# A change to a kernel

A Trainium2 kernel in Tile for eight cores. Each change is traced through the code before it is run; then its result is given, and at the end why.

## The inputs

From the reference program:

~~~python
kernel_name = 'mk_early_fusion_d1_tok_img1024_r4_9833e4'
~~~

The reference program's inputs, by name, type and shape, before any split over the cores:

~~~text
x: bfloat16 [32, 3, 96, 96]
txt: bfloat16 [32, 32, 256]
L0_tok_W: bfloat16 [768, 256]
L0_tok_b: bfloat16 [256]
L0_tok_cls_token: bfloat16 [1, 1, 256]
L0_tok_pos_embedding: bfloat16 [1, 37, 256]
L0_tok_gamma: bfloat16 [256]
L0_tok_beta: bfloat16 [256]
L0_attn_Wq: bfloat16 [256, 1024]
L0_attn_Wk: bfloat16 [256, 1024]
L0_attn_Wv: bfloat16 [256, 1024]
L0_attn_Wo: bfloat16 [1024, 256]
L0_attn_rel_bias_table: bfloat16 [32, 16]
L0_ffn_gate_w: bfloat16 [256, 8]
L0_ffn_Wu: bfloat16 [8, 256, 64]
L0_ffn_Wv: bfloat16 [8, 256, 64]
L0_ffn_Wo: bfloat16 [8, 64, 256]
~~~

## The kernel

This version passes the check below.

~~~python
import math
import ml_dtypes
import numpy as np
import concourse.bass as bass
import concourse.tile as tile
from concourse import mybir
from concourse.replica_groups import get_cc_xor_peer_info
BF = mybir.dt.bfloat16
FH = mybir.dt.float16
F32 = mybir.dt.float32
ACT = mybir.ActivationFunctionType
ALU = mybir.AluOpType
AX = mybir.AxisListType
NB = 4
SI = 37
ST = 32
S = SI + ST
E = 256
H = 16
def input_shard_spec():
    cores = ("core_a", "core_b", "hbm")
    return {"x": (cores, None, None, None), "txt": (cores, None, None)}
def _bucket_onehot():
    rel = np.arange(-(S - 1), S)
    nb, max_exact, max_distance = 16, 8, 128
    out = (rel > 0).astype(np.int32) * nb
    rp = np.abs(rel)
    safe = np.maximum(rp, 1).astype(np.float32)
    large = max_exact + (
        np.log(safe / np.float32(max_exact)).astype(np.float32)
        / np.float32(math.log(max_distance / max_exact))
        * np.float32(nb - max_exact)
    ).astype(np.int32)
    large = np.minimum(large, nb - 1)
    bucket = out + np.where(rp < max_exact, rp, large)
    return (np.arange(32)[:, None] == bucket[None, :]).astype(np.float32)
C_ID = 0
C_TOK = 128
C_IOTA = C_TOK + 2 * SI
CA_W = C_IOTA + 8
def _constants():
    a = np.zeros((128, CA_W), np.float32)
    a[:, C_ID : C_ID + 128] = np.eye(128)
    for b in range(2):
        o = C_TOK + b * SI
        for i in range(SI):
            a[i, o + i] = 1.0
        a[SI, o] = 1.0
        a[SI + 1, o + 1 : o + SI] = 1.0
    a[:, C_IOTA : C_IOTA + 8] = np.arange(8)
    c = np.zeros((32, 2 * S), np.float32)
    c[:, : 2 * S - 1] = _bucket_onehot()
    return [m.astype(ml_dtypes.bfloat16) for m in (a, c)]
def kernel(tc, ins, outs):
    nc = tc.nc
    out = outs[0]
    x, txt = ins["x"], ins["txt"]
    cadram, chdram = [
        nc.inline_tensor(m, name=f"kconst{i}") for i, m in enumerate(_constants())
    ]
    ddram = nc.dram_tensor("relbias", [H, 2 * S], BF)
    import contextlib
    ET = mybir.EngineType
    NP = 4
    with contextlib.ExitStack() as es:
        sb = es.enter_context(tc.sbuf_pool(name="sb", bufs=1))
        wk = es.enter_context(tc.sbuf_pool(name="wk", bufs=4))
        pp = es.enter_context(tc.psum_pool(name="pp", bufs=1))
        wide = contextlib.ExitStack()
        pw = [wide.enter_context(tc.psum_pool(name="pw", bufs=1))]
        es.enter_context(
            tc.manual_schedule(engines={ET.PE, ET.Activation, ET.DVE, ET.SP, ET.Pool})
        )
        N0 = 2 * SI
        TN = [N0, N0, 128]
        C0 = [0, N0, 2 * N0]
        order = (2, 0, 1)
        def big(dtype=F32):
            shape = [128, 2, 512] if dtype == F32 else [128, 2, 1024]
            return pw[0].tile(shape, dtype, name="big", tag="big", bufs=2)
        def one(tag, dtype=F32):
            shape = [128, 512] if dtype == F32 else [128, 1024]
            return pp.tile(shape, dtype, name=tag, tag=tag, bufs=1)
        def accum():
            return [one("ac0"), one("ac1")]
        def banks(p):
            return p if isinstance(p, list) else [p[:, 0, :], p[:, 1, :]]
        nc.scalar.preload_act_table_set("natural_log_exp_and_others")
        XS = sb.tile([72, 1536], BF, name="XS")
        nc.sync.dma_start(
            out=XS[:], in_=x[:, :, :, :].rearrange("b c (h i) w -> (b c h) (i w)", h=6)
        )
        HT_ = sb.tile([128, E], BF, name="HT_")
        nc.scalar.dma_start(out=HT_[:], in_=txt[:, :, :].rearrange("b s e -> (b s) e"))
        def wload(name, src, k, eng=None):
            t = sb.tile([128, k, src.shape[-1]], BF, name=name)
            (eng or nc.sync).dma_start(out=t[:], in_=src.rearrange("(k p) e -> p k e", p=128))
            return t
        CA = sb.tile([128, CA_W], BF, name="CA")
        nc.sync.dma_start(out=CA[:], in_=cadram[:, :])
        TW = wload("TW", ins["L0_tok_W"][:, :], 6, nc.scalar)
        ADD = sb.tile([SI + 2, E], BF, name="ADD")
        nc.sync.dma_start(out=ADD[0:SI, :], in_=ins["L0_tok_pos_embedding"][0, :, :])
        CH = sb.tile([32, 2 * S], BF, name="CH")
        nc.scalar.dma_start(out=CH[:], in_=chdram[:, :])
        nc.sync.dma_start(out=ADD[SI : SI + 1, :], in_=ins["L0_tok_cls_token"][0, :, :])
        nc.sync.dma_start(out=ADD[SI + 1 : SI + 2, :], in_=ins["L0_tok_b"][:].unsqueeze(0))
        TAB = sb.tile([32, H], BF, name="TAB")
        nc.sync.dma_start(out=TAB[:], in_=ins["L0_attn_rel_bias_table"][:, :])
        WQ = wload("WQ", ins["L0_attn_Wq"][:, :], 2)
        WV = wload("WV", ins["L0_attn_Wv"][:, :], 2)
        WK = wload("WK", ins["L0_attn_Wk"][:, :], 2)
        PTs = [[sb.tile([128, NB, SI], BF, name=f"PT{ih}{c}") for c in range(3)] for ih in range(2)]
        for ih in range(2):
            for c in range(3):
                nc.gpsimd.memset(PTs[ih][c][:, :, 0:1], 0.0)
        GAM = sb.tile([2 * SI, E], BF, name="GAM")
        nc.gpsimd.dma_start(out=GAM[:], in_=ins["L0_tok_gamma"][:].unsqueeze(0).to_broadcast([2 * SI, E]))
        BET = sb.tile([2 * SI, E], BF, name="BET")
        nc.gpsimd.dma_start(out=BET[:], in_=ins["L0_tok_beta"][:].unsqueeze(0).to_broadcast([2 * SI, E]))
        ident = CA[:, C_ID : C_ID + 128]
        ZW = sb.tile([128, 512], BF, name="ZW")
        nc.vector.memset(ZW[:], 0.0)
        def warm(n, dst, cols=512):
            for _ in range(n):
                nc.tensor.matmul(dst[:, 0:cols], lhsT=ZW[:, 0:128], rhs=ZW[:, 0:cols], start=True, stop=True)
        warm(6, one("pc"))
        EPS = sb.tile([128, 1], F32, name="EPS")
        nc.vector.memset(EPS[:], 1e-5)
        ONES = sb.tile([128, 128], BF, name="ONES")
        nc.vector.memset(ONES[:], 1.0)
        ONS = sb.tile([S, S], BF, name="ONS")
        nc.gpsimd.memset(ONS[:], 1.0)
        EB = sb.tile([S, H, S], BF, name="EB")
        PB = sb.tile([128, NP, 2, NB * S], BF, name="PB")
        V = sb.tile([128, NB, 1024], FH, name="V")
        nc.gpsimd.memset(V[64:128], 0.0)
        nc.gpsimd.memset(PB[64:128], 0.0)
        V8 = sb.tile([128, 3, 8], F32, name="V8")
        nc.gpsimd.memset(V8[:], 0.0)
        I8 = sb.tile([128, 3, 8], mybir.dt.uint32, name="I8")
        nc.gpsimd.memset(I8[:], 0)
        XR = []
        for ih in range(2):
            xr = sb.tile([72, 6, 8, 16], BF, name=f"XR{ih}")
            src = XS[:].rearrange("p (i w j) -> p w i j", i=16, w=6)[:, :, ih * 8 : ih * 8 + 8, :]
            nc.vector.tensor_copy(out=xr[:], in_=src)
            XR.append(xr)
        pts = [big(BF), big(BF)]
        for ih in range(2):
            for wp in range(6):
                nc.tensor.transpose(
                    pts[ih][:, 0, wp * 72 : (wp + 1) * 72], XR[ih][:, wp].rearrange("p i j -> p (i j)"),
                    ident[0:72, 0:72],
                )
        def patch_evac(ih, c, eng):
            dst = PTs[ih][c][:, :, 1:SI].rearrange("p b (h w) -> p b h w", h=6)
            src = pts[ih][:, 0, 0:432].rearrange("p (w b c h) -> p c b h w", w=6, c=3, b=NB)[:, c]
            if eng == 0:
                nc.vector.tensor_copy(out=dst, in_=src)
            else:
                nc.scalar.copy(dst, src)
        def rstd(dst, var):
            nc.scalar.activation(dst, var, ACT.Ln, bias=EPS[0 : dst.shape[0], :])
            nc.scalar.activation(dst, dst, ACT.Exp, scale=-0.5)
        def bn(src, n):
            st = wk.tile([128, 6], F32, name="st")
            nc.vector.bn_stats(out=st[0:n, :], in_=src)
            return st
        def aggr(st, n):
            mv = wk.tile([128, 2], F32, name="mv")
            nc.vector.bn_aggr(out=mv[0:n, :], in_=st[0:n, :])
            rs = wk.tile([128, 1], F32, name="rs")
            rstd(rs[0:n, :], mv[0:n, 1:2])
            return mv, rs
        def normed(src, n, mv, rs):
            hn = wk.tile([128, E], FH, name="hn")
            nc.vector.tensor_scalar(
                out=hn[0:n, :], in0=src, scalar1=mv[0:n, 0:1], scalar2=rs[0:n, :], op0=ALU.subtract, op1=ALU.mult
            )
            return hn
        stT = bn(HT_[:], 128)
        mvT = wk.tile([128, 2], F32, name="mv")
        nc.vector.bn_aggr(out=mvT[:], in_=stT[:])
        rsT = wk.tile([128, 1], F32, name="rs")
        warm(2, one("pd"))
        for c in range(3):
            patch_evac(0, c, 0)
            patch_evac(1, c, 1)
        rstd(rsT[:], mvT[:, 1:2])
        I16 = sb.tile([128, 128], FH, name="I16")
        nc.vector.tensor_copy(out=I16[:], in_=ident)
        ident16 = I16[:]
        CN = sb.tile([128, 128], BF, name="CN")
        nc.gpsimd.memset(CN[:], -1.0 / E)
        CC = sb.tile([128, 128], BF, name="CC")
        nc.gpsimd.tensor_scalar(out=CC[:], in0=ident, scalar1=-1.0 / E, scalar2=None, op0=ALU.add)
        IH = sb.tile([128, 128], FH, name="IH")
        nc.gpsimd.tensor_scalar(out=IH[:], in0=ident, scalar1=0.5, scalar2=None, op0=ALU.mult)
        hnT = normed(HT_[:], 128, mvT, rsT)
        MXT = sb.tile([32, 1], F32, name="MXT")
        OKT = sb.tile([128, 1], BF, name="OKT")
        OKR = sb.tile([128, 1], BF, name="OKR")
        nc.vector.memset(OKT[:], 1.0)
        nc.vector.memset(OKR[:], 1.0)
        nc.vector.tensor_reduce(out=MXT[:], in_=TAB[:], axis=AX.X, op=ALU.max, apply_absolute_value=True)
        nc.vector.tensor_single_scalar(out=OKT[0:32, :], in_=MXT[:], scalar=23.0, op=ALU.is_le)
        ph = []
        def embed(t):
            p = one("pc") if t == 0 else one("ac0")
            ph.append(p[0:N0, 0:E])
            for i, (c, ih) in enumerate([(0, 0), (0, 1), (1, 0), (1, 1), (2, 0), (2, 1)]):
                nc.tensor.matmul(
                    ph[t], lhsT=PTs[ih][c][:].rearrange("p b t -> p (b t)")[:, N0 * t : N0 * (t + 1)],
                    rhs=TW[:, 2 * c + ih, :], start=(i == 0), stop=False,
                )
            nc.tensor.matmul(
                ph[t], lhsT=CA[0 : SI + 2, C_TOK : C_TOK + N0], rhs=ADD[:, :], start=False, stop=True
            )
        HNI = sb.tile([128, 2, NB * SI], FH, name="HNI")
        HNT = sb.tile([128, 2, 128], FH, name="HNT")
        embed(0)
        ptT = one("pd", FH)
        for k in range(2):
            nc.tensor.transpose(ptT[:, k * 128 : (k + 1) * 128], hnT[:, k * 128 : (k + 1) * 128], ident16)
        nc.scalar.copy(HNT[:].rearrange("p k s -> p (k s)"), ptT[:, 0:256])
        embed(1)
        pb = one("pd")
        nc.tensor.matmul(pb[0:H, 0 : 2 * S], lhsT=TAB[:, :], rhs=CH[:, :], start=True, stop=True)
        DB = sb.tile([H, 2 * S], BF, name="DB")
        def hankel():
            nc.sync.dma_start(out=ddram[:, :], in_=DB[:])
            src = ddram[:, 0:S]
            nc.sync.dma_start(out=EB[:], in_=bass.AP(src.tensor, src.offset, [[1, S], [2 * S, H], [1, S]]))
        QT = sb.tile([128, 8, NB * S], FH, name="QT")
        KT = sb.tile([128, 8, NB * S], FH, name="KT")
        def seq_cols(dst, j0, nj, s0, s1):
            return dst[:, j0 : j0 + nj, :].rearrange("p j (b s) -> p j b s", b=NB)[:, :, :, s0:s1]
        def qk_text(W, js=range(8), p=None):
            p = p or big()
            for j in js:
                for k in range(2):
                    nc.tensor.matmul(
                        p[:, j // 4, (j % 4) * 128 : (j % 4 + 1) * 128],
                        lhsT=W[:, k, j * 128 : (j + 1) * 128], rhs=HNT[:, k, :],
                        start=(k == 0), stop=(k == 1), skip_group_check=True,
                    )
            return p
        def rev(ap, s0, s1):
            hi = S - 1 - s0
            lo = S - 1 - s1
            return ap[:, :, :, hi:lo:-1] if lo >= 0 else ap[:, :, :, hi::-1]
        def qk_dst(dst, j0, nj, s0, s1):
            if dst is KT:
                return seq_cols(dst, j0, nj, s0, s1)
            return rev(dst[:, j0 : j0 + nj, :].rearrange("p j (b s) -> p j b s", b=NB), s0, s1)
        def qk_text_evac(p, dst, half):
            src = p[:, half, :].rearrange("p (j b s) -> p j b s", j=4, b=NB)
            nc.scalar.copy(qk_dst(dst, 4 * half, 4, SI, S), src)
        VP = [sb.tile([128, 1024], FH, name=f"VP{t}") for t in range(3)]
        def project_v(t, g, p):
            n = TN[t]
            for k in range(2):
                lhs = HNT[:, k, :] if t == 2 else HNI[:, k, N0 * t : N0 * (t + 1)]
                nc.tensor.matmul(
                    p[0:n, :], lhsT=lhs, rhs=WV[:, k, g * 512 : (g + 1) * 512], start=(k == 0), stop=(k == 1),
                )
            return p
        def evac_v(t, g, p, on_act):
            n = TN[t]
            dst = VP[t][0:n, g * 512 : (g + 1) * 512]
            if on_act:
                nc.scalar.copy(dst, p[0:n, :])
            else:
                nc.vector.tensor_copy(out=dst, in_=p[0:n, :])
        def place_v(t, g0=0, g1=2):
            nb, n, r0 = (4, 32, SI) if t == 2 else (2, SI, 0)
            c = slice(g0 * 512, g1 * 512)
            for bb in range(nb):
                b = bb if t == 2 else 2 * t + bb
                eng = nc.gpsimd if bb % 2 else nc.sync
                eng.dma_start(out=V[r0 : r0 + n, b, c], in_=VP[t][n * bb : n * bb + n, c])
        pq = qk_text(WQ)
        pvT = [one("ac1"), one("ac0")]
        HI = sb.tile([N0, 2, E], FH, name="HI")
        hi = [HI[:, t, :] for t in range(2)]
        xh = [None, None]
        def ln1_a(t, ln):
            xh[t] = wk.tile([N0, E], F32, name="xh")
            nc.vector.scalar_tensor_tensor(
                out=xh[t][:], in0=ph[t], scalar=ln[0][0:N0, 0:1], in1=GAM[:], op0=ALU.subtract, op1=ALU.mult
            )
        def ln1_b(t, ln):
            nc.vector.scalar_tensor_tensor(
                out=hi[t], in0=xh[t][:], scalar=ln[1][0:N0, :], in1=BET[:], op0=ALU.mult, op1=ALU.add
            )
        pti = [None, None]
        hns = [None, None]
        def hn_transpose(t):
            pti[t] = one("pd" if t == 0 else "pc", FH)
            for k in range(2):
                nc.tensor.transpose(
                    pti[t][:, k * N0 : (k + 1) * N0], hns[t][0:N0, k * 128 : (k + 1) * 128], ident16[0:N0, 0:N0]
                )
        def hn_copy(t):
            nc.vector.tensor_copy(
                out=HNI[:, :, C0[t] : C0[t] + N0], in_=pti[t][:, 0 : 2 * N0].rearrange("p (k s) -> p k s", k=2)
            )
        ln10 = aggr(bn(ph[0], N0), N0)
        nc.scalar.activation(DB[:], pb[0:H, 0 : 2 * S], ACT.Exp)
        hankel()
        WO = wload("WO", ins["L0_attn_Wo"][:, :], 8)
        ln1_a(0, ln10)
        st1 = bn(ph[1], N0)
        ln1_b(0, ln10)
        ln11 = aggr(st1, N0)
        st0 = bn(hi[0], N0)
        ln1_a(1, ln11)
        ln20 = aggr(st0, N0)
        ln1_b(1, ln11)
        for g in range(2):
            project_v(2, g, pvT[g])
        evac_v(2, 0, pvT[0], True)
        st1 = bn(hi[1], N0)
        hns[0] = normed(hi[0], N0, *ln20)
        ln21 = aggr(st1, N0)
        pk = qk_text(WK, range(0, 4))
        hn_transpose(0)
        evac_v(2, 1, pvT[1], True)
        qk_text(WK, range(4, 8), pk)
        hns[1] = normed(hi[1], N0, *ln21)
        hn_copy(0)
        hn_transpose(1)
        hn_copy(1)
        place_v(2)
        pv0 = [one("ac1"), None]
        project_v(0, 0, pv0[0])
        qk_text_evac(pq, QT, 0)
        qk_text_evac(pk, KT, 0)
        qk_text_evac(pq, QT, 1)
        def qk_image(j0, nj, p, which=(0, 1)):
            for i in which:
                W = (WQ, WK)[i]
                for j in range(nj):
                    for k in range(2):
                        nc.tensor.matmul(
                            p[i][:, j * 148 : (j + 1) * 148],
                            lhsT=W[:, k, (j0 + j) * 128 : (j0 + j + 1) * 128], rhs=HNI[:, k, :],
                            start=(k == 0), stop=(k == 1), skip_group_check=True,
                        )
            return p
        def qk_image_evac(p, j0, nj, on_dve=False):
            for i, dst in enumerate((QT, KT)):
                src = p[i][:, 0 : nj * 148].rearrange("p (j b s) -> p j b s", j=nj, b=NB)
                if i == 0 and not on_dve:
                    nc.scalar.copy(qk_dst(dst, j0, nj, 0, SI), src)
                else:
                    nc.vector.tensor_copy(out=qk_dst(dst, j0, nj, 0, SI), in_=src)
        CT = sb.tile([128, 8, NB * S], FH, name="CT")
        CK = sb.tile([16, NB * S], F32, name="CK")
        STs, PRs, PDs, PCs, LDs, RDs = {}, {}, {}, {}, {}, {}
        def scores(j):
            st = big()
            STs[j] = st
            for b in range(NB):
                for p in range(2):
                    nc.tensor.matmul(
                        st[0:S, p, b * S : (b + 1) * S],
                        lhsT=KT[64 * p : 64 * p + 64, j, b * S : (b + 1) * S],
                        rhs=QT[64 * p : 64 * p + 64, j, b * S : (b + 1) * S],
                        start=True, stop=True, skip_group_check=True,
                    )
        def probs(j):
            PR = wk.tile([S, 2, NB, S], BF, name="PR")
            nc.scalar.activation(
                PR[:].rearrange("k p b q -> k p (b q)"), STs[j][0:S, :, 0 : NB * S], ACT.Exp, scale=0.125
            )
            PRs[j] = PR
        def biased(j):
            nc.vector.tensor_mul(
                out=PB[0:S, j % NP].rearrange("k p (b q) -> k p b q", b=NB), in0=PRs[j][:],
                in1=EB[:, 2 * j : 2 * j + 2, :].unsqueeze(2).to_broadcast([S, 2, NB, S]),
            )
        def denom(j):
            PDs[j] = big()[:, 0, :] if j == 7 else one("pd")
            for p in range(2):
                nc.tensor.matmul(
                    PDs[j][64 * p : 64 * p + 64, 0 : NB * S], lhsT=ONES[:, 0:64], rhs=PB[:, j % NP, p, :],
                    start=True, stop=True,
                )
        def context(j):
            PCs[j] = big()[:, 0, :] if j in (5, 7) else one("pc")
            for b in range(NB):
                for p in range(2):
                    h = 2 * j + p
                    nc.tensor.matmul(
                        PCs[j][64 * p : 64 * p + 64, b * S : (b + 1) * S],
                        lhsT=V[:, b, h * 64 : (h + 1) * 64], rhs=PB[:, j % NP, p, b * S : (b + 1) * S],
                        start=True, stop=True, skip_group_check=True,
                    )
        def logden(j, check=True):
            LDs[j] = wk.tile([128, NB * S], F32, name="ld", bufs=8)
            nc.scalar.activation(LDs[j][:], PDs[j][:, 0 : NB * S], ACT.Ln)
            if check:
                nc.sync.dma_start(out=CK[2 * j : 2 * j + 2, :], in_=LDs[j][0:128:64, :])
        def inverse(j):
            RDs[j] = wk.tile([128, NB * S], F32, name="rd")
            nc.scalar.activation(RDs[j][:], LDs[j][:], ACT.Exp, scale=-1.0)
        def divide(j):
            pc = PCs[j][:, 0 : NB * S].rearrange("p (b s) -> p b s", b=NB)
            rv = RDs[j][:].rearrange("p (b s) -> p b s", b=NB)
            for c0, s0, s1 in ((0, 0, SI), (148, SI, S)):
                q = slice(S - 1 - s0, S - 1 - s1, -1) if s1 < S else slice(S - 1 - s0, None, -1)
                nc.vector.tensor_mul(
                    out=CT[:, j, c0 : c0 + NB * (s1 - s0)].rearrange("p (b s) -> p b s", b=NB),
                    in0=pc[:, :, q], in1=rv[:, :, q],
                )
        def views(acc):
            return [a[:, 0 : NB * S] for a in acc]
        def residual(acc):
            for i in range(2):
                for t in range(3):
                    n = TN[t]
                    src = HT_ if t == 2 else hi[t]
                    nc.tensor.matmul(
                        acc[i][:, C0[t] : C0[t] + n], lhsT=src[:, 128 * i : 128 * i + 128], rhs=ident[0:n, 0:n],
                        start=(t == 0), stop=False, skip_group_check=True,
                    )
        def out_proj(j, H2):
            for i in range(2):
                nc.tensor.matmul(
                    H2[i], lhsT=WO[:, j, 128 * i : 128 * i + 128], rhs=CT[:, j, :], start=False, stop=(j == 7),
                    skip_group_check=True,
                )
        p0 = qk_image(0, 3, [one("pd"), one("pc")], (1, 0))
        qk_image_evac(p0, 0, 3)
        evac_v(0, 0, pv0[0], False)
        place_v(0, 0, 1)
        pv1 = [one("ac0"), None]
        project_v(1, 0, pv1[0])
        evac_v(1, 0, pv1[0], False)
        place_v(1, 0, 1)
        qk_text_evac(pk, KT, 1)
        scores(0)
        probs(0)
        scores(1)
        probs(1)
        pv0[1] = one("pc")
        project_v(0, 1, pv0[1])
        biased(0)
        evac_v(0, 1, pv0[1], False)
        place_v(0, 1, 2)
        scores(2)
        probs(2)
        p1 = [one("ac1"), one("ac0")]
        qk_image(3, 3, p1, (0,))
        biased(1)
        qk_image(3, 3, p1, (1,))
        qk_image_evac(p1, 3, 3)
        denom(0)
        logden(0)
        pv1[1] = one("pc")
        project_v(1, 1, pv1[1])
        denom(1)
        inverse(0)
        logden(1)
        biased(2)
        evac_v(1, 1, pv1[1], False)
        place_v(1, 1, 2)
        scores(3)
        probs(3)
        inverse(1)
        p2 = [one("ac1"), one("ac0")]
        qk_image(6, 2, p2)
        biased(3)
        GW = wload("GW", ins["L0_ffn_gate_w"][:, :], 2)
        FU = sb.tile([128, 2, 512], BF, name="FU")
        FV = sb.tile([128, 2, 512], BF, name="FV")
        for W, nm in ((FU, "L0_ffn_Wu"), (FV, "L0_ffn_Wv")):
            for k in range(2):
                nc.sync.dma_start(
                    out=W[:, k, :].rearrange("p (e r) -> p e r", e=8),
                    in_=ins[nm][:, k * 128 : (k + 1) * 128, :].rearrange("e p r -> p e r"),
                )
        FO = wload("FO", ins["L0_ffn_Wo"][:, :, :].rearrange("e r d -> (e r) d"), 4)
        EV = [sb.tile([TN[t], 8, E], BF, name=f"EV{t}") for t in range(3)]
        for t in range(3):
            nc.gpsimd.memset(EV[t][:], 0.0)
        cc = es.enter_context(
            tc.collective(replica_groups=[list(range(8))], shared_outs=[EV[t][:] for t in range(3)], sems=3)
        )
        for j in range(8):
            if j not in (5, 7):
                context(j)
            if j == 6:
                context(7)
            divide(j)
            if j == 0:
                qk_image_evac(p2, 6, 2, True)
                acc = accum()
                H2 = views(acc)
            if j + 2 < 8:
                denom(j + 2)
                logden(j + 2)
            if j == 4:
                context(5)
            if j + 4 < 8:
                scores(j + 4)
                probs(j + 4)
                biased(j + 4)
            if j + 2 < 8:
                inverse(j + 2)
            if j == 1:
                residual(acc)
            if j >= 1:
                out_proj(j - 1, H2)
        out_proj(7, H2)
        X16 = [sb.tile([128, NB * S], FH, name=f"X16{i}") for i in range(2)]
        Y16 = sb.tile([128, 2, NB * S], FH, name="Y16")
        YS = [sb.tile([128, NB * S], BF, name=f"YS{i}") for i in range(2)]
        LV = sb.tile([128, 3], F32, name="LV")
        RT = sb.tile([128, 3], FH, name="RT")
        HM = sb.tile([128, 2, NB * S], FH, name="HM")
        SG = sb.tile([128, 4, NB * S], FH, name="SG")
        DV = sb.tile([128, 3, 2], F32, name="DV")
        th = sb.tile([128, 3, 2], F32, name="th")
        EQ = sb.tile([128, 3, 2, 8], F32, name="EQ")
        ER = sb.tile([128, 3, 2, 8], F32, name="ER")
        EW = sb.tile([128, 3, 2, 8], FH, name="EW")
        ES = sb.tile([128, 3, 8], FH, name="ES")
        EX = sb.tile([128, 3, 8, 64], FH, name="EX")
        O = [sb.tile([TN[t], E], BF, name=f"O{t}") for t in range(3)]
        SQ = sb.tile([16, NB * S], F32, name="SQ")
        OKC = sb.tile([16, NB * S], BF, name="OKC")
        NOK = sb.tile([1, 1], mybir.dt.int32, name="NOK")
        NALL = 16 * NB * S + (128 - 92) + 128
        def safe_rows():
            nc.gpsimd.tensor_mul(out=SQ[:], in0=CK[:], in1=CK[:])
            nc.gpsimd.tensor_scalar(out=OKC[:], in0=SQ[:], scalar1=1600.0, scalar2=None, op0=ALU.is_le)
        def safe_sum():
            pn = one("pc")
            for i in range(3):
                nc.tensor.matmul(
                    pn[0:92, 0:1], lhsT=OKC[:, 92 * i : 92 * i + 92], rhs=ONES[0:16, 0:1], start=(i == 0), stop=(i == 2)
                )
            return pn
        def safe_count():
            pn = one("pc")
            nc.tensor.matmul(pn[:, 0:1], lhsT=ONES[:, :], rhs=OKR[:], start=True, stop=False)
            nc.tensor.matmul(pn[:, 0:1], lhsT=ONES[:, :], rhs=OKT[:], start=False, stop=True)
            return pn
        def finish(H2, O, check):
            wide.close()
            with tc.psum_pool(name="pf", bufs=1) as pf:
                finish_in(pf, H2, O, check)
        def finish_in(pf, H2, O, check):
            def bank(i, dtype=F32):
                return pf.tile([128, 512 if dtype == F32 else 1024], dtype, name=f"e{i}", tag=f"e{i}", bufs=1)
            nc.vector.tensor_copy(out=X16[0][:], in_=H2[0])
            nc.scalar.copy(X16[1][:], H2[1])
            if check:
                safe_rows()
            warm(2, bank(0), 384)
            py = [bank(1), bank(2)]
            Y = [p[:, 0 : NB * S] for p in py]
            for i in range(2):
                for k in range(2):
                    nc.tensor.matmul(
                        Y[i], lhsT=(CC if i == k else CN)[:], rhs=X16[k][:], start=(k == 0), stop=(k == 1),
                    )
                nc.scalar.activation(YS[i][:], Y[i], ACT.Square)
                nc.vector.tensor_copy(out=Y16[:, i, :], in_=Y[i])
            warm(1, bank(0), 384)
            pvt = one("pd")
            for t in range(3):
                for k in range(2):
                    nc.tensor.matmul(
                        pvt[:, t : t + 1], lhsT=YS[k][:, C0[t] : C0[t] + 128], rhs=CN[:, 0:1],
                        start=(k == 0), stop=(k == 1), skip_group_check=True,
                    )
            nc.scalar.activation(LV[:], pvt[:, 0:3], ACT.Ln, scale=-1.0, bias=EPS[:])
            nc.scalar.activation(RT[:], LV[:], ACT.Exp, scale=-0.5)
            nc.scalar.preload_act_table_set("silu_and_others")
            back = accum()
            H2 = [back[0][0:N0, 0:E], back[0][0:N0, E : 2 * E], back[1][:, 0:E]]
            def transpose_back(t):
                for k in range(2):
                    nc.tensor.matmul(
                        H2[t][:, 128 * k : 128 * k + 128], lhsT=X16[k][:, C0[t] : C0[t] + TN[t]], rhs=ident16,
                        start=(k == 0 and t != 1), stop=False, skip_group_check=True,
                    )
            transpose_back(2)
            pg = bank(0)
            LG = [pg[:, t * 8 : t * 8 + 8] for t in range(3)]
            for t in range(3):
                for k in range(2):
                    nc.tensor.matmul(
                        LG[t], lhsT=Y16[:, k, C0[t] : C0[t] + 128], rhs=GW[:, k, :],
                        start=(k == 0), stop=(k == 1), skip_group_check=True,
                    )
            pr = bank(3)
            for t in range(3):
                n = TN[t]
                nc.tensor.matmul(
                    pr[:, C0[t] : C0[t] + n], lhsT=RT[0:n, t : t + 1].to_broadcast([n, 128]),
                    rhs=ident16[0:n, 0:n], start=True, stop=True, skip_group_check=True,
                )
            for k in range(2):
                nc.vector.tensor_mul(out=HM[:, k, :], in0=Y16[:, k, :], in1=pr[:, 0 : NB * S])
            SU, SV = {}, {}
            PX = {}
            def expert(c, i):
                PX[c, i] = bank((c % 2) * 3 if i == 0 else 1 + c % 2)
                for k in range(2):
                    nc.tensor.matmul(
                        PX[c, i][:, 0 : NB * S], lhsT=(FU, FV)[i][:, k, 128 * c : 128 * (c + 1)],
                        rhs=(HM, Y16)[i][:, k, :], start=(k == 0), stop=(k == 1),
                    )
            expert(0, 1)
            transpose_back(0)
            if check:
                pn = safe_sum()
            transpose_back(1)
            expert(1, 1)
            for t in range(3):
                nc.vector.max(out=V8[:, t, :], in_=LG[t])
            nc.vector.tensor_sub(out=DV[:], in0=V8[:, :, 0:2], in1=V8[:, :, 1::-1])
            nc.vector.tensor_mul(out=DV[:], in0=DV[:], in1=RT[:].unsqueeze(2).to_broadcast([128, 3, 2]))
            for t in range(3):
                nc.vector.max_index(out=I8[:, t, :], in_max=V8[:, t, :], in_values=LG[t])
            nc.scalar.activation(th[:], DV[:], ACT.Tanh, scale=0.5)
            nc.vector.tensor_tensor(
                out=EQ[:], in0=CA[:, C_IOTA : C_IOTA + 8].unsqueeze(1).unsqueeze(1).to_broadcast([128, 3, 2, 8]),
                in1=I8[:, :, 0:2].unsqueeze(3).to_broadcast([128, 3, 2, 8]), op=ALU.is_equal,
            )
            nc.vector.tensor_mul(
                out=ER[:].rearrange("p t i e -> p t (i e)"), in0=EQ[:].rearrange("p t i e -> p t (i e)"),
                in1=RT[:].unsqueeze(2).to_broadcast([128, 3, 16]),
            )
            if check:
                nc.vector.tensor_copy(out=OKR[0:92, :], in_=pn[0:92, 0:1])
            nc.vector.scalar_tensor_tensor(
                out=EW[:].rearrange("p t i e -> p (t i) e"),
                in0=th[:].rearrange("p t i -> p (t i)").unsqueeze(2).to_broadcast([128, 6, 8]), scalar=1.0,
                in1=ER[:].rearrange("p t i e -> p (t i) e"), op0=ALU.add, op1=ALU.mult,
            )
            nc.vector.tensor_add(out=ES[:], in0=EW[:, :, 0, :], in1=EW[:, :, 1, :])
            expert(0, 0)
            expert(1, 0)
            def act_u(c):
                SU[c] = wk.tile([128, NB * S], FH, name="su")
                nc.scalar.activation(SU[c][:], PX[c, 0][:, 0 : NB * S], ACT.Silu)
            def mul_v(c):
                SV[c] = wk.tile([128, NB * S], FH, name="sv")
                nc.vector.tensor_mul(out=SV[c][:], in0=PX[c, 1][:, 0 : NB * S], in1=SU[c][:])
            def gate(c):
                p = GP[c]()
                for t in order:
                    n = TN[t]
                    if c > 0:
                        nc.tensor.matmul(
                            p[:, C0[t] : C0[t] + n],
                            lhsT=EX[0:n, t, 2 * c : 2 * c + 2, :].rearrange("p e r -> p (e r)"),
                            rhs=IH[0:n, 0:n], start=True, stop=True, skip_group_check=True,
                        )
                        continue
                    for i in range(2):
                        nc.tensor.matmul(
                            p[64 * i : 64 * i + 64, C0[t] : C0[t] + n],
                            lhsT=ES[0:n, t, 2 * c + i : 2 * c + i + 1].to_broadcast([n, 64]),
                            rhs=IH[0:n, 0:n], start=True, stop=True, skip_group_check=True,
                        )
                PG[c] = GX[c] = p[:, 0 : NB * S]
            def gate_evac(c):
                gx = wk.tile([128, NB * S], FH, name="gx")
                nc.scalar.copy(gx[:], PG[c])
                GX[c] = gx[:]
            def gated(c):
                nc.vector.tensor_mul(out=SG[:, c, :], in0=GX[c], in1=SV[c][:])
            def ffn_out(c, tiles=order):
                for t in tiles:
                    n = TN[t]
                    nc.tensor.matmul(
                        H2[t], lhsT=SG[:, c, C0[t] : C0[t] + n], rhs=FO[:, c, :], start=False, stop=(c == 3),
                        skip_group_check=True,
                    )
            GX, PG = {}, {}
            GP = [lambda: one("pd"), lambda: one("pc"), lambda: bank(0), lambda: bank(3)]
            act_u(0)
            act_u(1)
            if check:
                pn = safe_count()
                nc.vector.tensor_copy(out=NOK[:], in_=pn[0:1, 0:1])
            def expand_gate(c, copy):
                copy(
                    EX[:, :, 2 * c : 2 * c + 2, :],
                    ES[:, :, 2 * c : 2 * c + 2].unsqueeze(3).to_broadcast([128, 3, 2, 64]),
                )
            expand_gate(1, nc.gpsimd.tensor_copy)
            expand_gate(2, nc.gpsimd.tensor_copy)
            mul_v(0)
            gate(0)
            expert(2, 0)
            expert(3, 0)
            act_u(2)
            act_u(3)
            expand_gate(3, nc.scalar.copy)
            mul_v(1)
            expert(2, 1)
            gate(1)
            gate_evac(1)
            expert(3, 1)
            gated(0)
            gate(2)
            gate_evac(2)
            gate(3)
            gate_evac(3)
            mul_v(2)
            ffn_out(0)
            gated(1)
            ffn_out(1)
            mul_v(3)
            gated(2)
            ffn_out(2, (2, 0))
            gated(3)
            ffn_out(3, (2,))
            ffn_out(2, (1,))
            ffn_out(3, (0, 1))
            nc.vector.tensor_copy(out=O[2][:], in_=H2[2])
            nc.scalar.copy(O[0][:], H2[0])
            nc.scalar.copy(O[1][:], H2[1])
        finish(H2, O, True)
        nok = nc.values_load(NOK[0:1, 0:1], min_val=0, max_val=NALL)
        with tc.If(nok < NALL):
            pb = one("pc")
            nc.tensor.matmul(
                pb[0:H, 0 : 2 * S], lhsT=TAB[:, :], rhs=CH[:, :], start=True, stop=True
            )
            nc.vector.tensor_scalar_mul(out=DB[:], in0=pb[0:H, 0 : 2 * S], scalar1=8.0)
            hankel()
            pw[0] = wide.enter_context(tc.psum_pool(name="px", bufs=1))
            SC = sb.tile([S, 2, NB, S], BF, name="SC")
            NM = sb.tile([S, 2 * NB], BF, name="NM")
            DG = sb.tile([S, 2, NB, S], BF, name="DG")
            acc2 = accum()
            residual(acc2)
            for j in range(8):
                st = big()
                STs[j] = st
                for p in range(2):
                    nc.tensor.matmul(
                        st[0:S, p, 0 : NB * S], lhsT=ident[0:S, 0:S],
                        rhs=EB[:, 2 * j + p, :].unsqueeze(1).to_broadcast([S, NB, S]),
                        start=True, stop=False, skip_group_check=True,
                    )
                for b in range(NB):
                    for p in range(2):
                        nc.tensor.matmul(
                            st[0:S, p, b * S : (b + 1) * S],
                            lhsT=KT[64 * p : 64 * p + 64, j, b * S : (b + 1) * S],
                            rhs=QT[64 * p : 64 * p + 64, j, b * S : (b + 1) * S],
                            start=False, stop=False, skip_group_check=True,
                        )
                nc.vector.tensor_copy(out=SC[:].rearrange("k p b q -> k p (b q)"), in_=st[0:S, :, 0 : NB * S])
                pm = one("pd", BF)
                for i in range(2 * NB):
                    nc.tensor.transpose(pm[0:S, 70 * i : 70 * i + S], SC[:, i // NB, i % NB, :], ident[0:S, 0:S])
                nc.vector.tensor_reduce(
                    out=NM[:], in_=pm[0:S, 0 : 140 * NB].rearrange("q (i k) -> q i k", k=70)[:, :, 0:S],
                    axis=AX.X, op=ALU.max, negate=True,
                )
                nc.vector.tensor_mul(
                    out=DG[:].rearrange("k p b q -> k (p b) q"),
                    in0=ident[0:S, 0:S].unsqueeze(1).to_broadcast([S, 2 * NB, S]),
                    in1=NM[:].unsqueeze(2).to_broadcast([S, 2 * NB, S]),
                )
                for p in range(2):
                    nc.tensor.matmul(
                        st[0:S, p, 0 : NB * S], lhsT=ONS[:], rhs=DG[:, p].rearrange("k b q -> k (b q)"),
                        start=False, stop=True, skip_group_check=True,
                    )
                nc.scalar.activation(PB[0:S, j % NP], st[0:S, :, 0 : NB * S], ACT.Exp, scale=0.125)
                denom(j)
                context(j)
                logden(j, False)
                inverse(j)
                divide(j)
                out_proj(j, views(acc2))
            OF = [sb.tile([TN[t], E], BF, name=f"OF{t}") for t in range(3)]
            finish(views(acc2), OF, False)
            for t in order:
                nc.gpsimd.tensor_copy(out=O[t][:], in_=OF[t][:])
        for arm in tc.SwitchCoreId([ET.Pool], n=256):
            r = arm.logical % 8
            peer = get_cc_xor_peer_info(arm.logical, r, node_id_4=arm.node_id_4)
            for t in order:
                cc.remote_dma(
                    EV[t][:, r, :], O[t][:], remote_sem=cc.sems[t], pid=peer.peer_pid,
                    routing_id=peer.peer_routing_id, dma_engine_mask=peer.peer_dma_mask,
                )
            if r == 0:
                inc = sum(
                    bin(get_cc_xor_peer_info(arm.logical ^ q, q, node_id_4=arm.node_id_4).peer_dma_mask).count("1")
                    for q in range(8)
                )
                for t in order:
                    cc.wait_inc(cc.sems[t], inc, acquire=[EV[t][:]])
        ov = out[:, :, :].rearrange("(r b) s e -> b s r e", b=NB)
        for t in order:
            nb, n, s0 = (NB, ST, SI) if t == 2 else (2, SI, 0)
            for b in range(nb):
                eng = nc.scalar if b % 2 else nc.sync
                eng.dma_start(
                    out=ov[b if t == 2 else 2 * t + b, s0 : s0 + n], in_=EV[t][n * b : n * b + n]
                )
~~~

## The check

Each version is built for the chip and then run in the instruction-level simulator with its race detector on. The run must end, and the outputs must be finite and agree with the reference within bounds. A version can fail by a data race, a semaphore race, a deadlock, NaN or inf, wrong values, a read of memory that it has not written, or a refusal by the build. The simulator fills memory that was never written with NaN and refuses most reads of bytes that still belong to an earlier tile. Tile gives a tile its slot at its first write; tiles of one tag take their slots in the order in which the code first writes them, while other ready work may be reordered; a deadlock over slots is found when the kernel is built. The race detector takes semaphore waits and drains, with what follows from them, as order. Queue order serves between TensorE's matmuls and transposes, except in the row-tile case below; on another engine it does not order a compute instruction's write after an earlier compute instruction's read, whatever the distance. It also counts as data races, when nothing orders them, two engines on one PSUM bank and 32-partition quadrant, reads included; two matmuls from different row tiles of one tiling mode into one bank and quadrant; and two Pool instructions in which different Q7 cores both read or both write the same 16 partitions, the cores being counted from each operand's start partition. A wait on an engine's compute instruction covers its earlier compute instructions. Most reads of SBUF or PSUM bytes last written under another tensor's name are refused, padding included.

## Change 1, to the kernel above

~~~diff
--- before.py
+++ after.py
@@ -568,8 +568,10 @@
                     nc.tensor.matmul(
                         Y[i], lhsT=(CC if i == k else CN)[:], rhs=X16[k][:], start=(k == 0), stop=(k == 1),
                     )
-                nc.scalar.activation(YS[i][:], Y[i], ACT.Square)
-                nc.vector.tensor_copy(out=Y16[:, i, :], in_=Y[i])
+            nc.vector.tensor_copy(out=Y16[:, 0, :], in_=Y[0])
+            nc.vector.tensor_mul(out=YS[0][:], in0=Y16[:, 0, :], in1=Y16[:, 0, :])
+            nc.scalar.activation(YS[1][:], Y[1], ACT.Square)
+            nc.scalar.copy(Y16[:, 1, :], Y[1])
             warm(1, bank(0), 384)
             pvt = one("pd")
             for t in range(3):
@@ -598,6 +600,16 @@
                         LG[t], lhsT=Y16[:, k, C0[t] : C0[t] + 128], rhs=GW[:, k, :],
                         start=(k == 0), stop=(k == 1), skip_group_check=True,
                     )
+            SU, SV = {}, {}
+            PX = {}
+            def expert(c, i):
+                PX[c, i] = bank(1 + c % 2) if i == 1 else bank(3) if c % 2 else one("pd")
+                for k in range(2):
+                    nc.tensor.matmul(
+                        PX[c, i][:, 0 : NB * S], lhsT=(FU, FV)[i][:, k, 128 * c : 128 * (c + 1)],
+                        rhs=(HM, Y16)[i][:, k, :], start=(k == 0), stop=(k == 1),
+                    )
+            expert(0, 1)
             pr = bank(3)
             for t in range(3):
                 n = TN[t]
@@ -605,35 +617,25 @@
                     pr[:, C0[t] : C0[t] + n], lhsT=RT[0:n, t : t + 1].to_broadcast([n, 128]),
                     rhs=ident16[0:n, 0:n], start=True, stop=True, skip_group_check=True,
                 )
-            for k in range(2):
-                nc.vector.tensor_mul(out=HM[:, k, :], in0=Y16[:, k, :], in1=pr[:, 0 : NB * S])
-            SU, SV = {}, {}
-            PX = {}
-            def expert(c, i):
-                PX[c, i] = bank((c % 2) * 3 if i == 0 else 1 + c % 2)
-                for k in range(2):
-                    nc.tensor.matmul(
-                        PX[c, i][:, 0 : NB * S], lhsT=(FU, FV)[i][:, k, 128 * c : 128 * (c + 1)],
-                        rhs=(HM, Y16)[i][:, k, :], start=(k == 0), stop=(k == 1),
-                    )
-            expert(0, 1)
             transpose_back(0)
+            transpose_back(1)
+            expert(1, 1)
             if check:
                 pn = safe_sum()
-            transpose_back(1)
-            expert(1, 1)
             for t in range(3):
                 nc.vector.max(out=V8[:, t, :], in_=LG[t])
             nc.vector.tensor_sub(out=DV[:], in0=V8[:, :, 0:2], in1=V8[:, :, 1::-1])
-            nc.vector.tensor_mul(out=DV[:], in0=DV[:], in1=RT[:].unsqueeze(2).to_broadcast([128, 3, 2]))
             for t in range(3):
                 nc.vector.max_index(out=I8[:, t, :], in_max=V8[:, t, :], in_values=LG[t])
+            nc.vector.tensor_mul(out=DV[:], in0=DV[:], in1=RT[:].unsqueeze(2).to_broadcast([128, 3, 2]))
+            for k in range(2):
+                nc.vector.tensor_mul(out=HM[:, k, :], in0=Y16[:, k, :], in1=pr[:, 0 : NB * S])
             nc.scalar.activation(th[:], DV[:], ACT.Tanh, scale=0.5)
-            nc.vector.tensor_tensor(
+            nc.gpsimd.tensor_tensor(
                 out=EQ[:], in0=CA[:, C_IOTA : C_IOTA + 8].unsqueeze(1).unsqueeze(1).to_broadcast([128, 3, 2, 8]),
                 in1=I8[:, :, 0:2].unsqueeze(3).to_broadcast([128, 3, 2, 8]), op=ALU.is_equal,
             )
-            nc.vector.tensor_mul(
+            nc.gpsimd.tensor_mul(
                 out=ER[:].rearrange("p t i e -> p t (i e)"), in0=EQ[:].rearrange("p t i e -> p t (i e)"),
                 in1=RT[:].unsqueeze(2).to_broadcast([128, 3, 16]),
             )
@@ -685,7 +687,7 @@
                         skip_group_check=True,
                     )
             GX, PG = {}, {}
-            GP = [lambda: one("pd"), lambda: one("pc"), lambda: bank(0), lambda: bank(3)]
+            GP = [lambda: bank(0), lambda: one("pc"), lambda: one("pd"), lambda: bank(3)]
             act_u(0)
             act_u(1)
             if check:
~~~

### Trace

1. The hunks, in order.
 - Hunk 1: Y[0] (tag e1) goes to `Y16[:, 0, :]` on DVE, then `YS[0] = Y16 * Y16`. Y[1] (tag e2) is squared and copied on ACT.
 - Hunk 2: `expert` moves above `pr`. Its banks become e1/e2 for i=1, e3 for i=0 with odd c, and pd for i=0 with even c. `expert(0, 1)` moves above the `pr` matmuls.
 - Hunk 3: the old definition goes. Both `transpose_back` calls and `expert(1, 1)` precede `safe_sum`. The `DV` multiply and the `HM` multiplies follow `max_index`. `EQ` and `ER` move from DVE to Pool.
 - Hunk 4: `GP[0]` becomes e0 and `GP[2]` becomes pd.

2. Does the new square read bytes not yet written? `tensor_mul(out=YS[0][:], in0=Y16[:, 0, :], in1=Y16[:, 0, :])` directly follows the DVE copy that writes `Y16[:, 0, :]`. The Trainium skill's VectorE page warns that a same-engine read-after-write through the pipeline is not safe without a semaphore. Tile tracks this RAW dependence and emits the wait, since no critical section surrounds it. Both inputs start at partition 0, so no different-quadrant pair arises. `YS[0]` is bf16, computed in fp32 from an fp16-rounded Y. The rounding, about 2^-11, is smaller than the bf16 rounding of the output.

3. ACT half: `activation(YS[1][:], Y[1], ACT.Square)` then `scalar.copy(Y16[:, 1, :], Y[1])`. Y[1] is e2 and Y[0] is e1, so ACT and DVE now read different banks. The k=0 and k=1 matmuls of both Y's are complete before either reader, by dependence. `YS[1]` and `Y16[:, 1]` are written whole before the `pvt`, LG and `expert` matmuls read them. No gap.

4. Slot chains, tag by tag, since each tag has one slot and manual scheduling keeps written order per engine.
 - e0: warm, warm, `pg`, then gate(0).
 - e1: py[0], PX[0,1], PX[2,1]. e2: py[1], PX[1,1], PX[3,1].
 - e3: `pr`, PX[1,0], PX[3,0], gate(3).
 - pd: `pvt`, PX[0,0], PX[2,0], gate(2).
 - pc: `safe_sum`, `safe_count`, gate(1).

5. Can PE stall on a slot whose release lies behind it?
 - `expert(0, 1)` needs py[0] free, whose only reader is the DVE copy to `Y16[:, 0]`. That copy waits only for Y[0]'s matmuls, issued earlier.
 - `pr` is the first e3 user and needs RT from ACT. ACT reaches RT after LV, which reads `pvt`; those matmuls precede on PE.
 - `expert(1, 1)` needs py[1], released by two ACT instructions issued before LV.
 - `expert(0, 0)` needs `pvt` free (the LV read) and HM from DVE.
 - `expert(1, 0)` needs `pr` free, i.e. both HM multiplies.

 DVE reaches HM after `max`, `max_index` and the `DV` operations, which need only LG and RT. All their producers are ahead of `expert(0, 0)` on PE, so there is no cycle.

6. Later uses.
 - gate(0) on e0 needs `pg` free after the three `max_index` reads, and ES. ES needs EW, which needs `th` from ACT and ER from Pool. ACT runs `th` before `act_u(0)`, so it does not wait on gate(0).
 - `expert(2, 0)` on pd waits for `act_u(0)`, issued on ACT ahead of `act_u(2)`. `expert(3, 0)` on e3 waits for `act_u(1)`.
 - `expert(2, 1)` on e1 waits for `mul_v(0)`, which needs only PX[0,1] and SU[0]. `expert(3, 1)` on e2 waits for `mul_v(1)`, issued before gate(1).
 - gate(2) on pd waits for `act_u(2)`; gate(3) on e3 for `act_u(3)`. Both are on ACT before `gate_evac(1)`.

 `gated(0)` reads e0 and nothing takes e0 afterwards. The chain completes on every engine.

7. Does `expert(0, 0)` on pd collide with another reader of that bank? Tile's release of `pvt` covers the LV read, and the next reader `act_u(0)` waits for the two matmuls. The columns written are 0:276 and the columns read are 0:276, on all 128 partitions. No unwritten byte is read.

8. The shared bank ac0: `transpose_back(0)` has start for k=0, clearing its bits over quadrants 0 to 2 (74 rows). `transpose_back(1)` uses start=False on columns 256:512. The order remains 0 then 1, and no later start touches ac0, so tile 1's columns are overwritten first and then accumulated. The moved `safe_sum` writes pc only.

9. Is Pool allowed these operands? `EQ` reads CA (SBUF bf16) and I8 (SBUF uint32) and writes SBUF F32; `ER` reads EQ and RT (SBUF fp16). No PSUM operand appears, and the Trainium skill's GPSIMD page forbids only PSUM among memories. Its elementwise path computes in fp32, where indices 0 to 7 are exact, so `is_equal` gives 0 or 1. The patterns have at most three free dims: [3,2,8] for EQ and [3,16] for ER. The page does not list each compare operation for Pool; `safe_rows` already places `is_le` on that engine, though through `tensor_scalar`, which leaves a little doubt.

10. Pool ordering: `EQ` needs I8 from the three DVE `max_index` instructions, and `ER` reads EQ. Both instructions start every operand at partition 0 over 128 partitions, so core k touches the same 16 partitions in each and cross-core staleness does not arise; Tile also tracks the RAW. DVE's EW waits for ER through Tile's semaphore. Pool's queue before them holds `safe_rows`, which waits on CK, filled by sync DMAs. Pool waits on nothing behind EW until `expand_gate(1, ...)`, after ER.

11. Does I8 hold the values EQ expects? `max_index` compares `V8[:, t, :]` with LG, both unscaled and untouched by the moved `DV` multiply. `DV` reads V8 before being scaled in place, then `th` reads it. The order subtract, multiply, tanh survives.

12. `OKR[0:92, :]` is copied from `pn` before `safe_count` reuses pc. `safe_sum` waits for OKC from Pool and `expert(1, 1)` ahead of it, neither of which depends on that copy. With `check` False, `pn` is never touched and gate(1) is next on pc. In the fallback the same chains start from `pvt` after `denom(7)`'s use of its own big tile and `logden`, with `pf` reopened; EQ's second write waits for earlier readers.

13. Weighing: no cycle, stale slot, missing write or altered value has appeared. The riskiest new access is the pair on Pool, EQ from uint32 and bf16 and then ER feeding DVE. It is closed by SBUF-only operands, matching cores and Tile's tracked dependences; next comes PX[0,0] on pd, closed by the LV read. The forecast is a pass, with some remaining doubt about Pool's acceptance of the compare.

Verdict before the run: it passes the check (chance of passing: 85 in 100).

### Result

The version was refused by the build.

~~~text
AssertionError: tensor_tensor on nc.gpsimd: is_equal with in0 dt.bfloat16, in1 dt.uint32 and out dt.float32 has no Pool-engine datapath: with a floating-point out the Pool engine runs only pow, or add, subtract and mult on floating-point inputs (neuron-cc: NCC_IBIR766 "the Pool engine only supports pow/add/subtract/mult for float TensorTensor", or NCC_IXCG966 / NCC_IXCG083 when in0 is a 32- or 64-bit integer); use nc.vector.tensor_tensor
~~~

## Trying a fix

The message refuses a `tensor_tensor` on `nc.gpsimd`: `is_equal`, in0 bfloat16, in1 uint32, out float32. Those are the operands of the `EQ` instruction: `CA`, `I8` and `EQ`. Change 1 moved it from `nc.vector` to `nc.gpsimd`. With a floating-point out, Pool permits pow, or add, subtract and mult on floating-point inputs; a compare is in neither list. The `is_le` in `safe_rows` is a `tensor_scalar` and proves nothing for this form. The repair has to supply an engine with the compare, so `EQ` alone returns to `nc.vector`, which ran it before. `ER` stays on Pool: it multiplies F32 `EQ` by FH `RT` into F32, within the message's list. The other Pool two-tensor instruction, `CK` times `CK` in `safe_rows`, is also a float multiply. No second compare needs mending.

~~~diff
--- before.py
+++ after.py
@@ -632,5 +632,5 @@
                 nc.vector.tensor_mul(out=HM[:, k, :], in0=Y16[:, k, :], in1=pr[:, 0 : NB * S])
             nc.scalar.activation(th[:], DV[:], ACT.Tanh, scale=0.5)
-            nc.gpsimd.tensor_tensor(
+            nc.vector.tensor_tensor(
                 out=EQ[:], in0=CA[:, C_IOTA : C_IOTA + 8].unsqueeze(1).unsqueeze(1).to_broadcast([128, 3, 2, 8]),
                 in1=I8[:, :, 0:2].unsqueeze(3).to_broadcast([128, 3, 2, 8]), op=ALU.is_equal,
~~~

The refused compare runs on DVE again with its old operands. The new path is DVE `EQ`, Pool `ER`, DVE `EW`. Pool has only `safe_rows` queued before `ER`, and `EW` follows `EQ` on DVE, so no cycle forms and Tile emits both waits. No storage is added. The mixed F32 and FH multiply on Pool and the changed bank chains, which the refusal may have hidden, are the remaining risk; a pass is likely. Chance of passing: 90 in 100.

The patched version passed the check.

The pass confirms that `EQ` on `nc.vector` with `ER` left on Pool meets the check, the changed bank chains included; the patched version was not run on a chip. It cures the fault and gives up only the Pool placement of `EQ`. The forecast's "Pool has only `safe_rows` queued before `ER`" is too narrow: memsets and `place_v` DMAs stand ahead too, and the fallback's `finish` omits `safe_rows`.

## Why change 1 failed

The deciding rule comes from the build's message: what Pool runs in a `tensor_tensor` depends on the operation together with the operands' dtypes. A compare with a floating-point out is outside it whatever the inputs are. Before the change the compare stood on DVE, so the rule never applied to it.

On a chip. The build refuses this version, so no program exists and nothing reaches a chip.

The trace in hindsight. Step 9 went wrong. It checked memory space, numeric exactness and the number of dims, then leaned on `safe_rows` already placing `is_le` on Pool, adding "though through `tensor_scalar`, which leaves a little doubt". That precedent does not carry over: `nc.gpsimd.tensor_scalar(out=OKC[:], in0=SQ[:], scalar1=1600.0, ...)` is another instruction, with one F32 tensor input and an immediate.

The printed lines gave all the facts to set against the rule: `op=ALU.is_equal`, `I8` declared `mybir.dt.uint32`, `EQ` declared `F32`. The rule itself is not in those lines; the build's message states it.

Step 13 named this pair as the riskiest access but closed it on SBUF operands, matching cores and dependences, none of which concerns the operation.

Step 3 also overstates one order: it has the matmuls of both Y's complete before either reader, while by dependence the DVE copy of `Y[0]` waits only for the matmuls of `Y[0]`, as step 5 says. Nothing in the result turns on this, since `Y[1]` lies in another bank.

The patched version keeps the rest of the change, with `EQ` on DVE after `HM`, and passes, so the refusal hid no second fault that this check finds.

To carry over. When an elementwise `tensor_tensor` moves from DVE to Pool, check the operation together with every operand's dtype against what Pool's `tensor_tensor` supports; a compare that Pool accepts in `tensor_scalar` is no evidence for it.
